# A change to a kernel

A Trainium2 kernel in raw Bass. Each change is traced through the code before it is run; then its result is given, and at the end why.

## The inputs

From the reference program:

~~~python
kernel_name = 'mk_adaln_d1_jaxref_r8_967b26'
~~~

The reference program's inputs, by name, type and shape:

~~~text
L0_attn_x: float32 [1, 2048, 128]
L0_attn_w_qkv: float32 [384, 128]
L0_attn_w_gated: float32 [128, 128]
L0_attn_w_proj: float32 [128, 128]
L0_attn_gn_weight: float32 [128]
L0_attn_gn_bias: float32 [128]
L0_ffn_weight_q: int8 [128, 128]
L0_ffn_weight_scale: float32 [128]
L0_ffn_bias: float32 [128]
L0_c: float32 [1, 128]
L0_wmod: float32 [128, 768]
~~~

## The kernel

This version passes the check below. Parts that the changes do not touch are left out, as marked.

~~~python
from contextlib import ExitStack
import numpy as np
import concourse.bass as bass
from concourse import mybir
F32 = mybir.dt.float32
BF16 = mybir.dt.bfloat16
I32 = mybir.dt.int32
ALU = mybir.AluOpType
ACT = mybir.ActivationFunctionType
AX = mybir.AxisListType
P = 128
T = 2048
C = 128
H, D = 16, 8
L = 32
NJ = P // L
NG = H // NJ
TILES = T // P
GT = 2
GROUPS = TILES // GT
GW = GT * P
NC = GW // L
SLOTS = NC + 1
# ... lines 24 to 27 left out
WIDTHS = dict(ident=P, ropec=TILES * 2 * D, ropes=TILES * 2 * D, mask=P, qdec=L, vdec=H, jmask=NJ, kmask=L,
# ... lines 29 to 33 left out
CONSTS = _n
def constants():
# ... lines 36 to 40 left out
    scale = ((half + 0.4 * D) / (1.4 * D))[None, :].astype(np.float64) ** ((t - T // 2) / 512.0)[:, None]
# ... lines 42 to 44 left out
    ropec = np.stack([table(cos * scale, cos * scale), table(cos / scale, cos / scale)], axis=1)
    ropes = np.stack([table(-sin * scale, sin * scale), table(-sin / scale, sin / scale)], axis=1)
    by_tile = lambda a: a.reshape(TILES, P, 2 * D).transpose(1, 0, 2).reshape(P, TILES * 2 * D)
    p = np.arange(P)
    pos = np.arange(L)
    head_of = p // D
    j, s = p // L, p % L
    head = NJ * np.arange(NG)[None, :] + j[:, None]
    mask = (pos[None, None, :] >= s[:, None, None]) * gamma[head][:, :, None] ** (-float(L)) * D ** -0.5
    c = {
# ... lines 55 to 58 left out
        "qdec": gamma[head_of][:, None] ** pos[None, :],
        "vdec": gamma[None, :] ** (L - p % L)[:, None],
        "jmask": (head_of % NJ)[:, None] == np.arange(NJ)[None, :],
        "kmask": ((head_of % NJ)[:, None] == (pos // D)[None, :]) * D ** -0.5,
        "decay": np.where(np.arange(SLOTS)[None, :] == 0, 0.0, gamma[head_of][:, None] ** float(L)),
# ... lines 64 to 66 left out
def build(nc, x, wqkv, wgate, wproj, gnw, gnb, wq8, wscale, fbias, cvec, wmod, consts, out):
    with ExitStack() as ctx:
        def sb(name, shape, dt=F32):
            return ctx.enter_context(nc.sbuf_tensor(name, shape, dt))
        def sem(name):
            return ctx.enter_context(nc.semaphore(name))
        X = sb("X", [P, TILES, C])
        K = sb("K", [P, CONSTS])
# ... lines 75 to 77 left out
        Wmod = sb("Wmod", [C, 6 * C])
# ... lines 79 to 82 left out
        const = {k: K[:, a:b] for k, (a, b) in AT.items()}
        ones = sb("ones", [P, P])
        expo = sb("expo", [P, GT])
        silu_c = sb("silu_c", [C, 1])
        silu_b = sb("silu_b", [C, P])
        mcol = sb("mcol", [C, 2])
        mrow = sb("mrow", [P, 4, C])
# ... lines 90 to 93 left out
        cb1 = sb("cb1", [P, C])
        WpG = sb("WpG", [C, C])
        gscale = sb("gscale", [P, C])
        gbias = sb("gbias", [P, C])
# ... lines 98 to 102 left out
        st1 = sb("st1", [P, TILES, 6])
        mv1 = sb("mv1", [P, TILES, 2])
        ve1 = sb("ve1", [P, TILES])
        rs1 = sb("rs1", [P, TILES])
        XN = sb("XN", [P, 2, GT, C])
        HT = sb("HT", [C, 2, GW])
        SG = sb("SG", [C, T])
# ... lines 110 to 113 left out
        QT = sb("QT", [C, 2, GW])
        QG = sb("QG", [C, 2, NG, GW])
        KX = sb("KX", [C, 2, NC, NJ, L])
        VX = sb("VX", [P, 2, NC, NG, L])
        VB = sb("VB", [P, 2, GT, NJ, C])
        AM = sb("AM", [P, 3, NJ * P])
        KV = sb("KV", [C, 2, L, SLOTS])
        SC = sb("SC", [C, 2, L, SLOTS])
        DEC = sb("DEC", [C, L, SLOTS])
        Y = sb("Y", [C, T])
        gst = sb("gst", [C, GROUPS, 6])
        gmv = sb("gmv", [C, 2])
        ge2 = sb("ge2", [C, 2])
        ghead = sb("ghead", [C, 2])
        gsq = sb("gsq", [C, 1])
        gve = sb("gve", [C, 1])
        grs = sb("grs", [C, 1])
# ... lines 131 to 144 stand in the diff
        xs = sb("xs", [P, TILES])
        rx = sb("rx", [P, TILES])
        U = sb("U", [P, 2, GT, C])
        rbias = sb("rbias", [P, 2])
        XQ = sb("XQ", [C, 2, GW], BF16)
        OUT = sb("OUT", [P, 2, GT, C])
        def bank(name):
            return ctx.enter_context(nc.psum_tensor(name, [P, 512], F32))
        pH = bank("pH")
        pQ = [bank("pQ0"), bank("pQ1")]
        pR = bank("pR")
# ... lines 156 to 167 stand in the diff
        qg_zeroed, vb_zeroed, vx_zeroed = sem("qg_zeroed"), sem("vb_zeroed"), sem("vx_zeroed")
        silu_ready, silu_rows = sem("silu_ready"), sem("silu_rows")
        mod_psum, mcol_ready, mrow_ready = sem("mod_psum"), sem("mcol_ready"), sem("mrow_ready")
        mod_step = sem("mod_step")
        gates_ready = sem("gates_ready")
        ln1_stats, ln1_mv, ln1_ve, ln1_rstd = sem("ln1_stats"), sem("ln1_mv"), sem("ln1_ve"), sem("ln1_rstd")
        xn_ready, ht_psum, ht_ready = sem("xn_ready"), sem("ht_psum"), sem("ht_ready")
        qkv_psum, qkv_read = sem("qkv_psum"), sem("qkv_read")
        g_psum, g_ready = sem("g_psum"), sem("g_ready")
        rope_parts, qk_ready, vd_ready = sem("rope_parts"), sem("qk_ready"), sem("vd_ready")
# ... lines 178 to 183 stand in the diff
        y_psum, y_ready, gn_stats = sem("y_psum"), sem("y_ready"), sem("gn_stats")
        gn_step, gn_psum, gn_ve, gn_rstd, gn_ready = (sem("gn_step"), sem("gn_psum"), sem("gn_ve"), sem("gn_rstd"),
                                                      sem("gn_ready"))
# ... lines 187 to 192 stand in the diff
        ffn_psum, out_ready = sem("ffn_psum"), sem("out_ready")
        out_stored = [sem("out_stored0"), sem("out_stored1")]
        x_tiles = x.rearrange("(n p) c -> p n c", p=P)
        out_tiles = out.rearrange("(n p) c -> p n c", p=P)
        block = ctx.enter_context(nc.Block())
        @block.sync
        def _(sp):
# ... lines 200 to 209 stand in the diff
            sp.dma_start(Gn[:, 0:1], gnw).then_inc(out_weights_loaded, 16)
            sp.dma_start(Gn[:, 1:2], gnb).then_inc(out_weights_loaded, 16)
            sp.dma_start(Frow[:, 0, :], wscale.partition_broadcast(P)).then_inc(out_weights_loaded, 16)
            sp.dma_start(Frow[:, 1, :], fbias.partition_broadcast(P)).then_inc(out_weights_loaded, 16)
            def spread_v(g):
                b = g % 2
                sp.wait_ge(vd_ready, GT * (g + 1))
                if g >= 2:
                    sp.wait_ge(kv_psum, g - 1)
                for m in range(NJ):
                    rows = slice(L * m, L * m + L)
# ... lines 221 to 227 stand in the diff
                    rows = slice(L * q, L * q + L)
# ... lines 229 to 240 stand in the diff
            for g in range(GROUPS):
                sp.wait_ge(out_ready, GT * (g + 1))
                sp.dma_start(out_tiles[:, GT * g:GT * g + GT, :], OUT[:, g % 2, :, :]).then_inc(out_stored[g % 2], 16)
            for b in range(2):
                sp.wait_ge(out_stored[b], 16 * (GROUPS // 2))
        @block.gpsimd
        def _(pool):
            pool.memset(ones[:], 1.0)
# ... lines 249 to 255 stand in the diff
                pool.tensor_scalar(ve[:, t], mv[:, t, 1], LN_EPS, None, ALU.add).then_inc(ve_ready, 1)
                pool.wait_ge(ve_ready, k)
                pool.tensor_tensor(rs[:, t], ve[:, t], expo[:], ALU.pow).then_inc(rs_ready, 1)
            def add_rotations(g):
                for i in range(GT):
                    n = GT * g + i
                    pool.wait_ge(rope_parts, 2 * (n + 1))
                    if g >= 2:
                        pool.wait_ge(kv_psum, g - 1)
# ... lines 265 to 273 stand in the diff
                    reciprocal_root(mv1, ve1, rs1, g + 1, ln1_mv, GT * (g + 2), ln1_ve, ln1_rstd, g + 2)
# ... lines 275 to 305 stand in the diff
                act.wait_ge(ht_psum, g + 1)
                if g >= 2:
                    act.wait_ge(g_psum, g - 1)
                act.activation(HT[:, b, :], pH[:, 0:GW], ACT.Identity, bias=mcol[:, 0:1], scale=mcol[:, 1:2])\
                    .then_inc(ht_ready, 1)
            def gate_in(g):
                act.wait_ge(g_psum, g + 1)
                act.activation(SG[:, GW * g:GW * g + GW], pH[:, GW:2 * GW], ACT.Silu).then_inc(g_ready, 1)
            def spread_k(g):
                act.wait_ge(consts_loaded, 16)
                act.wait_ge(kt_psum, g + 1)
                if g >= 2:
                    act.wait_ge(a_psum, GT * (g - 1))
                for j in range(NJ):
                    act.activation(KX[:, g % 2, :, j, :], pK[:, 0:GW].rearrange("p (n t) -> p n t", t=L), ACT.Copy,
                                   scale=const["jmask"][:, j:j + 1])\
                        .then_inc(kx_ready, 1)
            def spread_v(g):
                b = g % 2
                act.wait_ge(vx_zeroed, 1)
                act.wait_ge(vd_ready, GT * (g + 1))
                if g >= 2:
                    act.wait_ge(y_psum, g - 1)
                src = VD[:, b].rearrange("p i (q c) -> p i q c", q=NG)
                for m in range(NJ):
                    for j in range(NJ):
                        act.copy(VX[L * j:L * j + L, b, m::NJ, :, D * j:D * j + D],
                                 src[L * m:L * m + L, :, :, D * j:D * j + D]).then_inc(vx_ready, 1)
            def keep_y(g):
                act.wait_ge(y_psum, g + 1)
                act.copy(Y[:, GW * g:GW * g + GW], pY[:, 0:GW]).then_inc(y_ready, 1)
# ... lines 337 to 345 stand in the diff
                if g + 2 < GROUPS:
                    norm_in(g + 2)
                if g + 1 < GROUPS:
                    spread_v(g + 1)
                if g + 2 < GROUPS:
# ... lines 351 to 360 stand in the diff
                if g >= 2:
                    act.wait_ge(u_psum, g - 1)
                for i in range(GT):
# ... lines 364 to 381 stand in the diff
                dve.wait_ge(x_loaded[g], 16)
                for i in range(GT):
                    n = GT * g + i
                    dve.bn_stats(st1[:, n, :], X[:, n, :]).then_inc(ln1_stats, 1)
                for i in range(GT):
                    n = GT * g + i
                    dve.wait_ge(ln1_stats, n + 1)
                    dve.bn_aggr(mv1[:, n, :], st1[:, n, :]).then_inc(ln1_mv, 1)
            def ln1_apply(g):
                dve.wait_ge(ln1_rstd, g + 1)
                if g >= 2:
                    dve.wait_ge(ht_psum, g - 1)
                for i in range(GT):
                    n = GT * g + i
                    dve.tensor_scalar(XN[:, g % 2, i, :], X[:, n, :], mv1[:, n, 0:1], rs1[:, n:n + 1],
                                      ALU.subtract, ALU.mult).then_inc(xn_ready, 1)
            ropec = const["ropec"].rearrange("p (n a d) -> p n a d", n=TILES, a=2)
            ropes = const["ropes"].rearrange("p (n a r i) -> p n a r i", n=TILES, a=2, r=2)
            def rope(g, i):
                b = g % 2
                dve.wait_ge(consts_loaded, 16)
                n = GT * g + i
                ps = pQ[n % 2]
                dve.wait_ge(qkv_psum, n + 1)
                if n >= 2:
                    dve.wait_ge(qk_ready, n - 1)
                dve.tensor_tensor(T1[:, n % 2, :].rearrange("p (a h d) -> p a h d", a=2, h=H),
                                  ps[:, 0:2 * C].rearrange("p (a h d) -> p a h d", a=2, h=H),
                                  ropec[:, n, :, None, :].to_broadcast([P, 2, H, D]), ALU.mult)\
                    .then_inc(rope_parts, 1)
                for a in range(2):
                    src = ps[:, C * a:C * a + C].rearrange("p (h r i) -> p h r i", h=H, r=2)
                    ins = dve.tensor_tensor(
                        T2[:, n % 2, C * a:C * a + C].rearrange("p (h r i) -> p h r i", h=H, r=2),
                        src[:, :, ::-1, :], ropes[:, n, a, None, :, :].to_broadcast([P, H, 2, D // 2]), ALU.mult)
                ins.then_inc(rope_parts, 1)
                if i == 0 and g >= 2:
                    dve.wait_ge(vb_loaded[b], 16 * NJ * (g // 2))
                    dve.wait_ge(vx_ready, NJ * NJ * (g - 1))
                dve.tensor_tensor(VD[:, b, i, :].rearrange("p (h d) -> p h d", h=H),
                                  ps[:, 2 * C:3 * C].rearrange("p (h d) -> p h d", h=H),
                                  const["vdec"][:, :, None].to_broadcast([P, H, D]), ALU.mult)\
# ... lines 424 to 434 stand in the diff
                    dve.wait_ge(y_psum, g - 1)
                if g == 0:
                    dve.memset(KV[:, 0, :, 0:1], 0.0).then_inc(kv_ready, 1)
                else:
                    dve.wait_ge(states_ready, g)
                    dve.tensor_copy(KV[:, b, :, 0], SC[:, 1 - b, :, NC]).then_inc(kv_ready, 1)
                dve.wait_ge(kv_psum, g + 1)
                dve.tensor_tensor(KV[:, b, :, 1:SLOTS].rearrange("p e n -> p n e"),
                                  pR[:, GW:2 * GW].rearrange("p (n e) -> p n e", e=L),
                                  const["kmask"][:, None, :].to_broadcast([C, NC, L]), ALU.mult).then_inc(kv_ready, 1)
                dve.wait_ge(kv_ready, 2 * (g + 1))
                dve.tensor_tensor_scan(SC[:, b].rearrange("p e n -> p (e n)"), DEC[:].rearrange("p e n -> p (e n)"),
                                       KV[:, b].rearrange("p e n -> p (e n)"), 0.0, ALU.mult, ALU.add)\
                    .then_inc(states_ready, 1)
            def mask_scores(n):
# ... lines 450 to 452 left out
                dve.tensor_tensor(AM[:, n % 3, :].rearrange("p (m t) -> p m t", m=NJ),
                                  pA[n % 2][:].rearrange("p (m t) -> p m t", m=NJ),
                                  const["mask"][:, None, :].to_broadcast([P, NJ, P]), ALU.mult).then_inc(a_ready, 1)
            def group_stats(g):
                dve.wait_ge(y_ready, g + 1)
                dve.bn_stats(gst[:, g, :], Y[:, GW * g:GW * g + GW]).then_inc(gn_stats, 1)
            def gates():
                dve.wait_ge(mrow_ready, 1)
                raw = mrow[:, ::3, :]
                dve.scalar_tensor_tensor(gate_abs[:], raw, -1.0, raw, ALU.mult, ALU.max).then_inc(mod_step, 1)
                dve.tensor_scalar(gate_sgn[:], raw, 0.0, 2.0, ALU.is_ge, ALU.mult).then_inc(mod_step, 1)
                dve.tensor_scalar(cb1[:], mrow[:, 2, :], 1.0, None, ALU.add).then_inc(mod_step, 1)
# ... lines 465 to 469 left out
                dve.scalar_tensor_tensor(gate[:], gate_sgn[:], -1.0, gate_big[:], ALU.add, ALU.mult)\
                    .then_inc(mod_step, 1)
            def gated_weights():
                dve.wait_ge(mod_step, 8)
                dve.tensor_tensor(WpG[:], Wp[:], gate[:, 0, :], ALU.mult).then_inc(gates_ready, 1)
                dve.tensor_tensor(gbias[:], Frow[:, 1, :], gate[:, 1, :], ALU.mult).then_inc(gates_ready, 1)
                dve.tensor_tensor(gscale[:], Frow[:, 0, :], gate[:, 1, :], ALU.mult).then_inc(mod_step, 1)
                dve.wait_ge(mod_step, 9)
                dve.tensor_tensor(wf[:], wf0[:], gscale[:], ALU.mult).then_inc(mod_step, 1)
            def split_weights(k):
                part, rest, after = [(0, wf, wf1), (1, wf1, wf2), (2, wf2, None)][k]
                dve.wait_ge(mod_step, 10 + 2 * k)
                ins = dve.tensor_copy(wpart[:, part, :], rest[:])
                if after is None:
                    ins.then_inc(gates_ready, 1)
                else:
                    ins.then_inc(mod_step, 1)
# ... lines 487 to 492 stand in the diff
            dve.tensor_scalar(silu_b[:], silu_b[:], silu_c[:, 0:1], None, ALU.mult).then_inc(silu_rows, 1)
# ... lines 494 to 513 stand in the diff
                    decay_q(g + 1)
                for i in range(1, GT):
                    mask_scores(GT * g + i)
                if g + 1 < GROUPS:
                    states(g + 1)
                if g + 3 < GROUPS:
                    ln1(g + 3)
                if g + 2 < GROUPS:
                    for i in range(GT):
                        rope(g + 2, i)
                if g + 3 < GROUPS:
                    ln1_apply(g + 3)
# ... lines 526 to 533 left out
            group_stats(GROUPS - 1)
            dve.wait_ge(gn_stats, GROUPS)
# ... lines 536 to 538 left out
            dve.scalar_tensor_tensor(ge2[:, 1:2], gmv[:, 0:1], gmv[:, 0:1], gmv[:, 1:2], ALU.mult, ALU.add)\
                .then_inc(gn_step, 1)
            dve.wait_ge(gn_psum, 1)
            dve.tensor_copy(ghead[:], pR[:, 0:2]).then_inc(gn_step, 1)
            dve.wait_ge(gn_step, 3)
            dve.tensor_tensor(gsq[:], ghead[:, 0:1], ghead[:, 0:1], ALU.mult).then_inc(gn_step, 1)
            dve.wait_ge(gn_step, 4)
            dve.scalar_tensor_tensor(gve[:], ghead[:, 1:2], LN_EPS, gsq[:], ALU.add, ALU.subtract).then_inc(gn_ve, 1)
            dve.wait_ge(gn_rstd, 1)
            dve.tensor_tensor(gA[:], Gn[:, 0:1], grs[:], ALU.mult).then_inc(gn_ready, 1)
            dve.wait_ge(gn_ready, 1)
# ... lines 550 to 622 stand in the diff
                for i in range(GT):
                    ins = pe.transpose(pH[:, P * i:P * i + P], XN[:, g % 2, i, :], ident)
                ins.then_inc(ht_psum, 1)
            def project_qkv(g, i):
                n = GT * g + i
                pe.wait_ge(weights_loaded, 32)
                pe.wait_ge(ht_ready, g + 1)
                if n >= 2:
                    pe.wait_ge(vd_ready, n - 1)
                pe.matmul(pQ[n % 2][:, 0:3 * C], HT[:, g % 2, P * i:P * i + P], Wqkv[:], start=True, stop=True)\
                    .then_inc(qkv_psum, 1)
            def project_gate(g):
                pe.matmul(pH[:, GW:2 * GW], Wg[:], HT[:, g % 2, :], start=True, stop=True).then_inc(g_psum, 1)
            def transpose_qk(g):
                b = g % 2
                if g >= 1:
                    pe.wait_ge(kv_ready, 2 * g)
                    pe.wait_ge(kx_ready, NJ * g)
                for i in range(GT):
                    pe.wait_ge(qk_ready, GT * g + i + 1)
                    ins = pe.transpose(pR[:, P * i:P * i + P], QK[:, b, i, 0:C], ident)
                ins.then_inc(qt_psum, 1)
                for i in range(GT):
                    ins = pe.transpose(pK[:, P * i:P * i + P], QK[:, b, i, C:2 * C], ident)
                ins.then_inc(kt_psum, 1)
# ... lines 648 to 654 stand in the diff
                        ins = pe.matmul(pR[ch, GW + P * i:GW + P * i + P], QK[:, b, i, C + L * q:C + L * q + L],
                                        VB[:, b, i, :, ch], start=True, stop=True)
                ins.then_inc(kv_psum, 1)
            def scores(g, i):
                b, n = g % 2, GT * g + i
                if n >= 2:
                    pe.wait_ge(a_ready, n - 1)
                for m in range(NJ):
                    t = slice(P * i + L * m, P * i + L * m + L)
                    ins = pe.matmul(pA[n % 2][:, P * m:P * m + P],
                                    KX[:, b, NJ * i + m, :, :].rearrange("p j s -> p (j s)"), QG[:, b, :, t],
                                    start=True, stop=True)
                ins.then_inc(a_psum, 1)
            def times_v(g, i):
                b, n = g % 2, GT * g + i
                pe.wait_ge(a_ready, n + 1)
                for m in range(NJ):
                    k = NJ * i + m
                    for q in range(NG):
                        ins = pe.matmul(pY[L * q:L * q + L, L * k:L * k + L], VX[:, b, k, q, :],
                                        AM[:, n % 3, P * m + L * q:P * m + L * q + L],
                                        start=(k == 0), stop=False, skip_group_check=True)
                ins.then_inc(y_partial, 1)
            def times_states(g):
                b = g % 2
                for k in range(NC):
                    for q in range(NG):
# ... lines 682 to 731 stand in the diff
                    pe.wait_ge(xq_ready, g - 1)
# ... lines 733 to 738 stand in the diff
                for i in range(GT):
                    for w in range(3):
                        ins = pe.matmul(pF[b][:, P * i:P * i + P], XQ[:, b, P * i:P * i + P], wpart[:, w, :],
# ... lines 742 to 752 stand in the diff
    a = {k: np.asarray(v) for k, v in inputs.items()}
    order = np.arange(C).reshape(H, D // 2, 2).transpose(0, 2, 1).reshape(C)
    rows = np.concatenate([order, C + order, 2 * C + np.arange(C)])
    arrays = {
        "x": a["L0_attn_x"].reshape(T, C),
        "wqkv": a["L0_attn_w_qkv"][rows].T,
# ... lines 759 to 766 left out
        "wmod": a["L0_wmod"],
        "consts": constants(),
# ... lines 769 to 776 left out
~~~

## The check

Each version is built for the chip and then run in the instruction-level simulator with its race detector on. The run must end, and the outputs must be finite and agree with the reference within bounds. A version can fail by a data race, a semaphore race, a deadlock, NaN or inf, wrong values, a read of memory that it has not written, or a refusal by the build. The simulator fills memory that was never written with NaN and refuses most reads of bytes that still belong to an earlier tile.

## Change 1, to the kernel above

~~~diff
--- before.py
+++ after.py
@@ -131,14 +131,16 @@
         gA = sb("gA", [C, 1])
         gmA = sb("gmA", [C, 1])
         gB = sb("gB", [C, 1])
-        TY = sb("TY", [C, 2, GW])
-        OT = sb("OT", [C, 2, GW])
+        TY = sb("TY", [C, 4, GW])
+        OT = sb("OT", [C, 4, GW])
         X2 = sb("X2", [P, 4, GT, C])
         XB = sb("XB", [P, 4, GT, C])
         st2 = sb("st2", [P, TILES, 6])
         mv2 = sb("mv2", [P, TILES, 2])
         ve2 = sb("ve2", [P, TILES])
         rs2 = sb("rs2", [P, TILES])
+        nb2 = sb("nb2", [P, TILES])
+        Z = sb("Z", [P, 2, GT, C])
         ZC = sb("ZC", [P, 2, GT, C])
         H2 = sb("H2", [P, 2, GT, C])
         am = sb("am", [P, TILES])
@@ -156,12 +158,14 @@
         pK = bank("pK")
         pA = [bank("pA0"), bank("pA1")]
         pY = bank("pY")
-        pP = [pA[0], pA[1]]
+        pP = [pA[0], pA[1], pY, pH]
         pU = [pR, pK]
         pF = [pQ[0], pQ[1]]
         x_loaded = [sem(f"x_loaded{g}") for g in range(GROUPS)]
         consts_loaded = sem("consts_loaded")
+        ident_loaded = sem("ident_loaded")
         mod_loaded = sem("mod_loaded")
+        mod_rows_loaded = sem("mod_rows_loaded")
         weights_loaded = sem("weights_loaded")
         out_weights_loaded = sem("out_weights_loaded")
         dve_set = sem("dve_set")
@@ -178,6 +182,7 @@
         qt_psum, qt_ready, kt_psum, kx_ready = sem("qt_psum"), sem("qt_ready"), sem("kt_psum"), sem("kx_ready")
         qg_loaded = [sem("qg_loaded0"), sem("qg_loaded1")]
         vb_loaded = [sem("vb_loaded0"), sem("vb_loaded1")]
+        qg_spread = sem("qg_spread")
         vx_ready = sem("vx_ready")
         kv_psum, kv_ready, states_ready = sem("kv_psum"), sem("kv_ready"), sem("states_ready")
         a_psum, a_ready, y_partial = sem("a_psum"), sem("a_ready"), sem("y_partial")
@@ -187,6 +192,7 @@
         ty_ready, ot_ready, proj_psum, x2_ready = sem("ty_ready"), sem("ot_ready"), sem("proj_psum"), sem("x2_ready")
         xb_ready = sem("xb_ready")
         ln2_stats, ln2_mv, ln2_ve, ln2_rstd = sem("ln2_stats"), sem("ln2_mv"), sem("ln2_ve"), sem("ln2_rstd")
+        nb2_ready = sem("nb2_ready")
         z_ready, zc_ready, h2_ready = sem("z_ready"), sem("zc_ready"), sem("h2_ready")
         amax_ready, xs_ready, rx_ready = sem("amax_ready"), sem("xs_ready"), sem("rx_ready")
         u_ready, u_psum, xq_ready = sem("u_ready"), sem("u_psum"), sem("xq_ready")
@@ -200,10 +206,14 @@
             def load_x(g):
                 sp.dma_start(X[:, GT * g:GT * g + GT, :], x_tiles[:, GT * g:GT * g + GT, :]).then_inc(x_loaded[g], 16)
             load_x(0)
+            sp.dma_start(K[:, 0:P], consts[:, 0:P]).then_inc(ident_loaded, 16)
             sp.dma_start(Wqkv[:], wqkv).then_inc(weights_loaded, 16)
             load_x(1)
+            sp.dma_start(K[:, P:CONSTS], consts[:, P:CONSTS]).then_inc(consts_loaded, 16)
             sp.dma_start(Wg[:], wgate).then_inc(weights_loaded, 16)
-            for g in range(2, GROUPS):
+            load_x(2)
+            sp.dma_start(Wmod[:, 2 * C:6 * C], wmod[:, 2 * C:6 * C]).then_inc(mod_rows_loaded, 16)
+            for g in range(3, GROUPS):
                 load_x(g)
             sp.dma_start(Wp[:], wproj).then_inc(out_weights_loaded, 16)
             sp.dma_start(W8[:], wq8).then_inc(out_weights_loaded, 16)
@@ -221,7 +231,7 @@
                     sp.dma_start(VB[rows, b, :, m, :], VD[rows, b, :, :]).then_inc(vb_loaded[b], 16)
             def spread_q(g):
                 b = g % 2
-                sp.wait_ge(qt_ready, g + 1)
+                sp.wait_ge(qt_ready, g)
                 if g >= 2:
                     sp.wait_ge(y_psum, g - 1)
                 for q in range(NG):
@@ -229,12 +239,9 @@
                     sp.dma_start(QG[rows, b, q, :], QT[rows, b, :]).then_inc(qg_loaded[b], 16)
             sp.wait_ge(vb_zeroed, 1)
             spread_v(0)
-            sp.wait_ge(qg_zeroed, 1)
-            spread_q(0)
+            spread_v(1)
             for g in range(GROUPS):
                 if g + 1 < GROUPS:
-                    if g == 0:
-                        spread_v(1)
                     spread_q(g + 1)
                 if g + 2 < GROUPS:
                     spread_v(g + 2)
@@ -249,7 +256,7 @@
             pool.memset(expo[:], -0.5)
             pool.memset(rbias[:, 0:1], ROUND)
             pool.memset(rbias[:, 1:2], -ROUND)
-            pool.memset(VB[:], 0.0).then_inc(vb_zeroed, 1)
+            pool.memset(VX[:], 0.0).then_inc(vx_zeroed, 1)
             def reciprocal_root(mv, ve, rs, g, mv_ready, n, ve_ready, rs_ready, k):
                 pool.wait_ge(mv_ready, n)
                 t = slice(GT * g, GT * g + GT)
@@ -265,9 +272,9 @@
                     pool.tensor_tensor(QK[:, g % 2, i, :], T1[:, n % 2, :], T2[:, n % 2, :], ALU.add)\
                         .then_inc(qk_ready, 1)
             reciprocal_root(mv1, ve1, rs1, 0, ln1_mv, GT, ln1_ve, ln1_rstd, 1)
+            reciprocal_root(mv1, ve1, rs1, 1, ln1_mv, GT * 2, ln1_ve, ln1_rstd, 2)
             pool.memset(QG[:], 0.0).then_inc(qg_zeroed, 1)
-            reciprocal_root(mv1, ve1, rs1, 1, ln1_mv, GT * 2, ln1_ve, ln1_rstd, 2)
-            pool.memset(VX[:], 0.0).then_inc(vx_zeroed, 1)
+            pool.memset(VB[:], 0.0).then_inc(vb_zeroed, 1)
             add_rotations(0)
             for g in range(1, GROUPS):
                 if g + 1 < GROUPS:
@@ -275,31 +282,26 @@
                 add_rotations(g)
             pool.wait_ge(gn_ve, 1)
             pool.tensor_tensor(grs[:], gve[:], expo[:, 0:1], ALU.pow).then_inc(gn_rstd, 1)
-            def gated(g):
-                pool.wait_ge(ty_ready, g + 1)
-                if g >= 2:
-                    pool.wait_ge(proj_psum, g - 1)
-                pool.tensor_tensor(OT[:, g % 2, :], TY[:, g % 2, :], SG[:, GW * g:GW * g + GW], ALU.mult)\
-                    .then_inc(ot_ready, 1)
-            gated(0)
-            gated(1)
-            for g in range(GROUPS):
-                reciprocal_root(mv2, ve2, rs2, g, ln2_mv, GT * (g + 1), ln2_ve, ln2_rstd, g + 1)
-                if g + 2 < GROUPS:
-                    gated(g + 2)
-                if g >= 4:
-                    pool.wait_ge(out_ready, GT * (g - 3))
-                pool.tensor_tensor(XB[:, g % 4], X2[:, g % 4], gbias[:, None, :].to_broadcast([P, GT, C]), ALU.add)\
-                    .then_inc(xb_ready, 1)
+            for g in range(GROUPS + 1):
+                if g < GROUPS:
+                    reciprocal_root(mv2, ve2, rs2, g, ln2_mv, GT * (g + 1), ln2_ve, ln2_rstd, g + 1)
+                    if g >= 4:
+                        pool.wait_ge(out_ready, GT * (g - 3))
+                    pool.tensor_tensor(XB[:, g % 4], X2[:, g % 4], gbias[:, None, :].to_broadcast([P, GT, C]),
+                                       ALU.add).then_inc(xb_ready, 1)
+                if g >= 1:
+                    h = g - 1
+                    pool.wait_ge(zc_ready, h + 1)
+                    if h >= 2:
+                        pool.wait_ge(u_ready, GT * (h - 1))
+                    pool.tensor_tensor(H2[:, h % 2], ZC[:, h % 2], mrow[:, 1:2, :].to_broadcast([P, GT, C]), ALU.add)\
+                        .then_inc(h2_ready, 1)
         @block.scalar
         def _(act):
             act.dma_start(Cc[:], cvec).then_inc(mod_loaded, 16)
-            act.dma_start(Wmod[:], wmod).then_inc(mod_loaded, 16)
-            act.dma_start(K[:], consts).then_inc(consts_loaded, 16)
+            act.dma_start(Wmod[:, 0:2 * C], wmod[:, 0:2 * C]).then_inc(mod_loaded, 16)
             act.wait_ge(mod_loaded, 32)
             act.activation(silu_c[:], Cc[:], ACT.Silu).then_inc(silu_ready, 1)
-            act.wait_ge(mod_psum, 1)
-            act.copy(mrow[:], pA[1][:].rearrange("p (a c) -> p a c", a=4)).then_inc(mrow_ready, 1)
             def norm_in(g):
                 b = g % 2
                 act.wait_ge(mcol_ready, 2)
@@ -337,9 +339,11 @@
             norm_in(0)
             gate_in(0)
             norm_in(1)
+            act.wait_ge(mod_psum, 2)
+            act.copy(mrow[:], pA[1][:].rearrange("p (a c) -> p a c", a=4)).then_inc(mrow_ready, 1)
+            spread_v(0)
+            spread_k(0)
             gate_in(1)
-            spread_k(0)
-            spread_v(0)
             for g in range(GROUPS):
                 if g + 1 < GROUPS:
                     spread_k(g + 1)
@@ -351,10 +355,18 @@
                     gate_in(g + 2)
                 keep_y(g)
             def normed_y(g):
-                if g >= 2:
-                    act.wait_ge(ot_ready, g - 1)
-                act.activation(TY[:, g % 2, :], Y[:, GW * g:GW * g + GW], ACT.Identity, bias=gB[:], scale=gA[:])\
+                if g >= 4:
+                    act.wait_ge(ot_ready, g - 3)
+                act.activation(TY[:, g % 4, :], Y[:, GW * g:GW * g + GW], ACT.Identity, bias=gB[:], scale=gA[:])\
                     .then_inc(ty_ready, 1)
+            def normed_x(g):
+                act.wait_ge(nb2_ready, g + 1)
+                if g >= 2:
+                    act.wait_ge(zc_ready, g - 1)
+                for i in range(GT):
+                    n = GT * g + i
+                    act.activation(Z[:, g % 2, i, :], X2[:, g % 4, i, :], ACT.Identity, bias=nb2[:, n:n + 1],
+                                   scale=rs2[:, n:n + 1]).then_inc(z_ready, 1)
             def quantize(g):
                 b = g % 2
                 act.wait_ge(rx_ready, g + 1)
@@ -364,18 +376,24 @@
                     n = GT * g + i
                     act.activation(U[:, b, i, :], H2[:, b, i, :], ACT.Identity, bias=rbias[:, 0:1],
                                    scale=rx[:, n:n + 1]).then_inc(u_ready, 1)
+            def unbias(g):
+                b = g % 2
                 act.wait_ge(u_psum, g + 1)
                 if g >= 2:
                     act.wait_ge(ffn_psum, g - 1)
                 act.activation(XQ[:, b, :], pU[b][:, 0:GW], ACT.Identity, bias=rbias[:, 1:2]).then_inc(xq_ready, 1)
             act.wait_ge(gn_ready, 2)
-            normed_y(0)
-            normed_y(1)
-            normed_y(2)
-            for g in range(GROUPS):
+            for g in range(3):
+                normed_y(g)
+            for g in range(GROUPS + 3):
+                if g < GROUPS:
+                    normed_x(g)
                 if g + 3 < GROUPS:
                     normed_y(g + 3)
-                quantize(g)
+                if 1 <= g <= GROUPS:
+                    quantize(g - 1)
+                if 2 <= g <= GROUPS + 1:
+                    unbias(g - 2)
         @block.vector
         def _(dve):
             def ln1(g):
@@ -424,11 +442,20 @@
                     .then_inc(vd_ready, 1)
             def decay_q(g):
                 dve.wait_ge(qt_psum, g + 1)
-                if g >= 2:
-                    dve.wait_ge(qg_loaded[g % 2], 16 * NG * (g // 2))
+                if g >= 3:
+                    dve.wait_ge(qg_loaded[g % 2], 16 * NG * (g // 2 - (g % 2 == 0)))
                 dve.tensor_tensor(QT[:, g % 2, :].rearrange("p (n t) -> p n t", t=L),
                                   pR[:, 0:GW].rearrange("p (n t) -> p n t", t=L),
                                   const["qdec"][:, None, :].to_broadcast([C, NC, L]), ALU.mult).then_inc(qt_ready, 1)
+            def decay_q_spread(g):
+                dve.wait_ge(qt_psum, g + 1)
+                dve.wait_ge(qg_zeroed, 1)
+                for q in range(NG):
+                    rows = slice(L * q, L * q + L)
+                    dve.tensor_tensor(QG[rows, g % 2, q, :].rearrange("p (n t) -> p n t", t=L),
+                                      pR[rows, 0:GW].rearrange("p (n t) -> p n t", t=L),
+                                      const["qdec"][rows, None, :].to_broadcast([L, NC, L]), ALU.mult)\
+                        .then_inc(qg_spread, 1)
             def states(g):
                 b = g % 2
                 if g >= 2:
@@ -487,6 +514,8 @@
                     dve.wait_ge(mod_step, 11 + 2 * k)
                     dve.tensor_tensor(after[:], rest[:], wpart[:, part, :], ALU.subtract).then_inc(mod_step, 1)
             ln1(0)
+            ln1(1)
+            ln1_apply(0)
             dve.wait_ge(silu_ready, 1)
             dve.memset(silu_b[:], 1.0).then_inc(mod_step, 1)
             dve.wait_ge(mod_step, 1)
@@ -494,20 +523,18 @@
             dve.wait_ge(mod_psum, 1)
             dve.tensor_copy(mcol[:, 0:1], pA[0][:, 0:1]).then_inc(mcol_ready, 1)
             dve.tensor_scalar(mcol[:, 1:2], pA[0][:, 1:2], 1.0, None, ALU.add).then_inc(mcol_ready, 1)
-            ln1_apply(0)
-            ln1(1)
             dve.wait_ge(consts_loaded, 16)
             dve.tensor_copy(DEC[:], const["decay"][:, None, :].to_broadcast([C, L, SLOTS])).then_inc(mod_step, 1)
+            ln1_apply(1)
             for i in range(GT):
                 rope(0, i)
-            ln1_apply(1)
             ln1(2)
-            decay_q(0)
+            rope(1, 0)
+            decay_q_spread(0)
+            rope(1, 1)
+            ln1_apply(2)
             dve.wait_ge(mod_step, 2)
-            for i in range(GT):
-                rope(1, i)
             states(0)
-            ln1_apply(2)
             for g in range(GROUPS):
                 mask_scores(GT * g)
                 if g + 1 < GROUPS:
@@ -550,73 +577,87 @@
             dve.tensor_tensor(gmA[:], ghead[:, 0:1], gA[:], ALU.mult).then_inc(gn_step, 1)
             dve.wait_ge(gn_step, 5)
             dve.tensor_tensor(gB[:], Gn[:, 1:2], gmA[:], ALU.subtract).then_inc(gn_ready, 1)
-            def ln2(g):
+            def gated(g):
+                dve.wait_ge(ty_ready, g + 1)
+                if g >= 4:
+                    dve.wait_ge(proj_psum, g - 3)
+                dve.tensor_tensor(OT[:, g % 4, :], TY[:, g % 4, :], SG[:, GW * g:GW * g + GW], ALU.mult)\
+                    .then_inc(ot_ready, 1)
+            def residual(g):
                 b = g % 4
                 dve.wait_ge(proj_psum, g + 1)
                 if g >= 4:
                     dve.wait_ge(xb_ready, g - 3)
-                    dve.wait_ge(zc_ready, GT * (g - 3))
+                    dve.wait_ge(z_ready, GT * (g - 3))
                 dve.tensor_tensor(X2[:, b], X[:, GT * g:GT * g + GT, :],
-                                  pP[g % 2][:, 0:GW].rearrange("p (i c) -> p i c", i=GT), ALU.add).then_inc(x2_ready, 1)
+                                  pP[b][:, 0:GW].rearrange("p (i c) -> p i c", i=GT), ALU.add).then_inc(x2_ready, 1)
+            def ln2(g):
                 dve.wait_ge(x2_ready, g + 1)
                 for i in range(GT):
-                    dve.bn_stats(st2[:, GT * g + i, :], X2[:, b, i, :]).then_inc(ln2_stats, 1)
+                    dve.bn_stats(st2[:, GT * g + i, :], X2[:, g % 4, i, :]).then_inc(ln2_stats, 1)
                 for i in range(GT):
                     n = GT * g + i
                     dve.wait_ge(ln2_stats, n + 1)
                     dve.bn_aggr(mv2[:, n, :], st2[:, n, :]).then_inc(ln2_mv, 1)
+            def shift(g):
+                t = slice(GT * g, GT * g + GT)
+                dve.wait_ge(ln2_rstd, g + 1)
+                dve.scalar_tensor_tensor(nb2[:, t], mv2[:, t, 0], -1.0, rs2[:, t], ALU.mult, ALU.mult)\
+                    .then_inc(nb2_ready, 1)
             def modulate(g):
-                b = g % 2
-                if g >= 2:
-                    dve.wait_ge(u_ready, GT * (g - 1))
-                for i in range(GT):
-                    n = GT * g + i
-                    dve.scalar_tensor_tensor(ZC[:, b, i, :], X2[:, g % 4, i, :], mv2[:, n, 0:1], cb1[:],
-                                             ALU.subtract, ALU.mult).then_inc(zc_ready, 1)
-                dve.wait_ge(ln2_rstd, g + 1)
-                for i in range(GT):
-                    n = GT * g + i
-                    dve.wait_ge(zc_ready, n + 1)
-                    dve.scalar_tensor_tensor(H2[:, b, i, :], ZC[:, b, i, :], rs2[:, n:n + 1], mrow[:, 1, :],
-                                             ALU.mult, ALU.add).then_inc(h2_ready, 1)
+                dve.wait_ge(z_ready, GT * (g + 1))
+                if g >= 2:
+                    dve.wait_ge(h2_ready, g - 1)
+                dve.tensor_tensor(ZC[:, g % 2], Z[:, g % 2], cb1[:, None, :].to_broadcast([P, GT, C]), ALU.mult)\
+                    .then_inc(zc_ready, 1)
+            def finish(g, i):
+                b, n = g % 2, GT * g + i
+                dve.wait_ge(ffn_psum, g + 1)
+                dve.wait_ge(xb_ready, g + 1)
+                if g >= 2:
+                    dve.wait_ge(out_stored[b], 16 * (g // 2))
+                dve.scalar_tensor_tensor(OUT[:, b, i, :], pF[b][:, P * i:P * i + P], xs[:, n:n + 1],
+                                         XB[:, g % 4, i, :], ALU.mult, ALU.add).then_inc(out_ready, 1)
             def scales(g):
                 t = slice(GT * g, GT * g + GT)
-                dve.wait_ge(h2_ready, GT * (g + 1))
+                dve.wait_ge(h2_ready, g + 1)
                 dve.tensor_reduce(am[:, t], H2[:, g % 2], AX.X, ALU.max, apply_absolute_value=True)\
                     .then_inc(amax_ready, 1)
+                if g >= 2:
+                    finish(g - 2, 0)
                 dve.wait_ge(amax_ready, g + 1)
                 dve.tensor_scalar(xs[:, t], am[:, t], Q_EPS, 1.0 / Q_MAX, ALU.max, ALU.mult).then_inc(xs_ready, 1)
+                if g >= 2:
+                    finish(g - 2, 1)
                 dve.wait_ge(xs_ready, g + 1)
                 dve.reciprocal(rx[:, t], xs[:, t]).then_inc(rx_ready, 1)
-            def finish(g):
-                b = g % 2
-                dve.wait_ge(ffn_psum, g + 1)
-                dve.wait_ge(xb_ready, g + 1)
-                if g >= 2:
-                    dve.wait_ge(out_stored[b], 16 * (g // 2))
-                for i in range(GT):
-                    n = GT * g + i
-                    dve.scalar_tensor_tensor(OUT[:, b, i, :], pF[b][:, P * i:P * i + P], xs[:, n:n + 1],
-                                             XB[:, g % 4, i, :], ALU.mult, ALU.add).then_inc(out_ready, 1)
-            for g in range(GROUPS + 2):
+            for g in range(3):
+                gated(g)
+            for g in range(GROUPS + 3):
+                if g < GROUPS:
+                    residual(g)
+                if 1 <= g <= GROUPS:
+                    modulate(g - 1)
                 if g < GROUPS:
                     ln2(g)
+                if g + 3 < GROUPS:
+                    gated(g + 3)
+                if g < GROUPS:
+                    shift(g)
                 if 1 <= g <= GROUPS:
-                    modulate(g - 1)
                     scales(g - 1)
-                if g >= 2:
-                    finish(g - 2)
+                if g > GROUPS:
+                    for i in range(GT):
+                        finish(g - 3, i)
         @block.tensor
         def _(pe):
             ident = const["ident"]
             pe.wait_ge(mod_loaded, 32)
             pe.wait_ge(silu_ready, 1)
             pe.matmul(pA[0][:, 0:1], Wmod[:, 0:C], silu_c[:], start=True, stop=True)
-            pe.matmul(pA[0][:, 1:2], Wmod[:, C:2 * C], silu_c[:], start=True, stop=True)
-            pe.wait_ge(silu_rows, 1)
-            pe.matmul(pA[1][:], silu_b[:], Wmod[:, 2 * C:6 * C], start=True, stop=True).then_inc(mod_psum, 1)
+            pe.matmul(pA[0][:, 1:2], Wmod[:, C:2 * C], silu_c[:], start=True, stop=True).then_inc(mod_psum, 1)
             def transpose_x(g):
-                pe.wait_ge(consts_loaded, 16)
+                pe.wait_ge(ident_loaded, 16)
                 pe.wait_ge(xn_ready, GT * (g + 1))
                 if g >= 1:
                     pe.wait_ge(g_ready, g)
@@ -648,7 +689,10 @@
             def chunk_states(g):
                 b = g % 2
                 pe.wait_ge(vb_loaded[b], 16 * NJ * (g // 2 + 1))
-                pe.wait_ge(qt_ready, g + 1)
+                if g == 0:
+                    pe.wait_ge(qg_spread, NG)
+                else:
+                    pe.wait_ge(qt_ready, g)
                 for i in range(GT):
                     for q in range(NG):
                         ch = slice(L * q, L * q + L)
@@ -682,50 +726,59 @@
                         ins = pe.matmul(pY[L * q:L * q + L, L * k:L * k + L], SC[:, b, :, k],
                                         QG[:, b, q, L * k:L * k + L], start=False, stop=True, skip_group_check=True)
                 ins.then_inc(y_psum, 1)
-            for g in range(2):
-                transpose_x(g)
-                for i in range(GT):
-                    project_qkv(g, i)
-                project_gate(g)
+            transpose_x(0)
+            for i in range(GT):
+                project_qkv(0, i)
+            project_gate(0)
+            transpose_x(1)
+            pe.wait_ge(mod_rows_loaded, 16)
+            pe.wait_ge(silu_rows, 1)
+            pe.matmul(pA[1][:], silu_b[:], Wmod[:, 2 * C:6 * C], start=True, stop=True).then_inc(mod_psum, 1)
+            project_qkv(1, 0)
             transpose_qk(0)
+            project_qkv(1, 1)
+            project_gate(1)
             chunk_states(0)
             pe.wait_ge(mrow_ready, 1)
             pe.wait_ge(mcol_ready, 2)
             for g in range(GROUPS):
                 b = g % 2
+                if g == 0:
+                    pe.wait_ge(qg_spread, NG)
+                else:
+                    pe.wait_ge(qg_loaded[b], 16 * NG * ((g + 1) // 2 if b else g // 2))
+                pe.wait_ge(kx_ready, NJ * (g + 1))
+                scores(g, 0)
                 if g + 1 < GROUPS:
                     transpose_qk(g + 1)
-                pe.wait_ge(qg_loaded[b], 16 * NG * (g // 2 + 1))
-                pe.wait_ge(kx_ready, NJ * (g + 1))
-                scores(g, 0)
+                scores(g, 1)
                 if g + 2 < GROUPS:
                     transpose_x(g + 2)
-                scores(g, 1)
                 pe.wait_ge(vx_ready, NJ * NJ * (g + 1))
                 if g >= 1:
                     pe.wait_ge(y_ready, g)
                 times_v(g, 0)
-                if g + 1 < GROUPS:
-                    chunk_states(g + 1)
                 if g + 2 < GROUPS:
                     project_qkv(g + 2, 0)
                 times_v(g, 1)
                 if g + 2 < GROUPS:
                     project_qkv(g + 2, 1)
                     project_gate(g + 2)
+                if g + 1 < GROUPS:
+                    chunk_states(g + 1)
                 pe.wait_ge(states_ready, g + 1)
                 times_states(g)
             pe.wait_ge(gn_step, 2)
             pe.matmul(pR[:, 0:2], const["heads"], ge2[:], start=True, stop=True).then_inc(gn_psum, 1)
             def project_out(g):
-                b = g % 2
+                b = g % 4
                 pe.wait_ge(ot_ready, g + 1)
-                if g >= 2:
-                    pe.wait_ge(x2_ready, g - 1)
+                if g >= 4:
+                    pe.wait_ge(x2_ready, g - 3)
                 for i in range(GT):
                     ins = pe.matmul(pP[b][:, P * i:P * i + P], OT[:, b, P * i:P * i + P], WpG[:], start=True, stop=True)
                 ins.then_inc(proj_psum, 1)
-            def feed_forward(g):
+            def transpose_u(g):
                 b = g % 2
                 pe.wait_ge(u_ready, GT * (g + 1))
                 if g >= 2:
@@ -733,6 +786,8 @@
                 for i in range(GT):
                     ins = pe.transpose(pU[b][:, P * i:P * i + P], U[:, b, i, :], ident)
                 ins.then_inc(u_psum, 1)
+            def feed_forward(g):
+                b = g % 2
                 pe.wait_ge(xq_ready, g + 1)
                 if g >= 2:
                     pe.wait_ge(out_ready, GT * (g - 1))
@@ -742,11 +797,15 @@
                                         start=(w == 0), stop=(w == 2))
                 ins.then_inc(ffn_psum, 1)
             pe.wait_ge(gates_ready, 3)
-            project_out(0)
-            for g in range(GROUPS):
-                if g + 1 < GROUPS:
-                    project_out(g + 1)
-                feed_forward(g)
+            for g in range(3):
+                project_out(g)
+            for g in range(GROUPS + 1):
+                if g < GROUPS:
+                    transpose_u(g)
+                if g >= 1:
+                    feed_forward(g - 1)
+                if g + 3 < GROUPS:
+                    project_out(g + 3)
 def kernel(**inputs):
     import concourse.bacc as bacc
     from concourse.bass_utils import run_bass_kernel_spmd as run
~~~

### Trace

1. Hunks in order.
 - Buffers: TY and OT go from 2 to 4 slots; nb2 [P,16] and Z [P,2,GT,C] are new.
 - Banks and semaphores: pP becomes pA0, pA1, pY, pH. New semaphores are ident_loaded, mod_rows_loaded, qg_spread and nb2_ready.
 - SP loads: K is split into the ident columns and the rest; columns 2C:6C of Wmod move to SP under mod_rows_loaded.
 - SP spreads: spread_q waits `qt_ready, g`; spread_q(0) is gone; spread_v(1) comes earlier.
 - Pool: memset order is VX, QG, VB; `gated` moves to DVE; the H2 add arrives on Pool.
 - ACT: the mrow copy waits mod_psum 2; spread_v(0) precedes spread_k(0); normed_y uses 4 slots; normed_x is new; quantize is split into quantize and unbias.
 - DVE: decay_q_spread(0) writes QG directly; the prologue is reordered; the tail becomes residual, modulate, ln2, gated, shift, scales, finish.
 - PE: the mod matmul is split in two; the prologue and main loop are reordered; project_out uses 4 banks; transpose_u and feed_forward are split.

2. Loads. Is each byte written before its read? PE's first two matmuls read Wmod columns 0:2C after `pe.wait_ge(mod_loaded, 32)`, covering Cc and that half. The row matmul waits `mod_rows_loaded, 16` and `silu_rows, 1`. The transposes wait `ident_loaded, 16`; `ident=P` is first in WIDTHS, but the lines that build AT are left out. DVE and ACT readers of the rest of K wait consts_loaded. mod_psum has two increments, both from PE: 1 frees pA0 for mcol and 2 frees pA1 for mrow. These close.

3. QG for group 0. decay_q_spread(0) waits qt_psum 1 and qg_zeroed 1, then writes QG[32q:32q+32, 0, q, :] from pR on the same rows, one PSUM and one SBUF input starting on the same partition. That matches the slots the DMA filled. PE waits `qg_spread, NG` before chunk_states(0) and scores(0,0), which closes both the pR overwrite and the QG read.

4. Shifted counts. decay_q(1) brings qt_ready to 1, so spread_q(1) waiting 1 is right; spread_q(7) waits 7, reached by decay_q(7). chunk_states(g) waits g and agrees. Slot 0 of QG is first DMA-loaded at g=2: PE waits 64*(2//2)=64, which is one spread. Slot 1 at g=1 waits 64*1 and at g=3 64*2. decay_q(4) waits 64*(2-1)=64, spread_q(2) complete, before overwriting QT slot 0. For spread_q(1), the zeroing is ordered because DVE waited qg_zeroed before decay_q(1). Closed.

5. Does the prologue stall? DVE issues ln1(0), ln1(1), ln1_apply(0), then the silu work, ln1_apply(1), rope(0,0), rope(0,1), ln1(2), rope(1,0), decay_q_spread(0), rope(1,1). Pool does both reciprocal_root calls, needing only ln1_mv 2 and 4, then the memsets and add_rotations(0). PE runs transpose_x(1), the row matmul, project_qkv(1,0) (vd_ready 1, ht_ready 2), then transpose_qk(0) (qk_ready 2), which feeds decay_q_spread(0). project_qkv(1,1) needs vd_ready 2, which rope(0,1) gives. ACT's spread_v(0) needs vd_ready 2, and spread_k(0) needs kt_psum 1. None waits on something behind itself.

6. Main loop, g=0: scores(0,0), transpose_qk(1) (kv_ready 2 from states(0), kx_ready NJ), scores(0,1), transpose_x(2) (g_ready 2 from gate_in(1)), times_v(0,0), project_qkv(2,0) (vd_ready 3), times_v(0,1), project_qkv(2,1) (vd_ready 4), chunk_states(1). DVE reaches decay_q(1) after mask_scores(0), and states(1) waits kv_psum 2. Rope(1) already gave vd_ready 4, so moving chunk_states behind project_qkv does not block. At g=3, project_qkv(5,1) asks for vd_ready 10, given by rope(4,1) in DVE trip 2. At g=7 the g+1 and g+2 branches drop out, leaving scores, times_v and times_states. This part closes on the printed lines; lines 526 to 533, at the end of DVE's loop, are left out.

7. Reused banks pY and pH in the tail. project_out(2) writes pY only after ot_ready 3, hence after ACT's normed_y, which follows keep_y(7) in ACT's queue; the Trainium skill describes ACT as strict FIFO, and group_stats also waited for y_ready. pH's last reader is gate_in(7), before keep_y(7). No fault shows there.

8. Tail start. ACT runs `for g in range(3): normed_y(g)`, so ty_ready reaches 3. DVE runs gated(0), gated(1), gated(2) with waits 1, 2, 3, giving ot_ready 3. PE runs project_out(0), (1), (2), so proj_psum becomes 3. PE then stops in transpose_u(0) at u_ready 2.

9. First tail trip on DVE, g=0: residual(0) needs proj_psum 1, which is met. modulate is skipped because g=0. ln2(0) runs and gives ln2_mv 2, so Pool produces rs2 and ln2_rstd 1. Next comes `if g + 3 < GROUPS: gated(g + 3)`, that is gated(3), whose first line is `dve.wait_ge(ty_ready, g + 1)` with g=3: ty_ready >= 4. shift(0) is behind it.

10. Who raises ty_ready to 4? Only normed_y(3), whose slot wait does not apply because 3 < 4. On ACT, trip g=0 issues `normed_x(g)` first and `normed_y(g + 3)` after it. normed_x(0) starts with `act.wait_ge(nb2_ready, g + 1)`: nb2_ready >= 1. Could something else raise nb2_ready? Its only increment is in shift, and shift(0) is on DVE after gated(3).

11. The cycle is therefore: DVE in gated(3) waits for ACT's normed_y(3); that is queued behind normed_x(0); normed_x(0) waits for DVE's shift(0); shift(0) is queued behind gated(3). Values freeze at ty_ready 3 and nb2_ready 0. Could either engine pass its blocked instruction? The Trainium skill (the PSUM page) says ScalarE and VectorE queues are strict FIFO, and the waits themselves sit in each engine's program order. Four slots of TY do not help, because the order of issue is at fault rather than storage.

12. Remaining places, briefly. Pool gets through XB(0), then waits for ln2_mv 4, which needs DVE trip 1. PE remains at u_ready 2, which needs quantize(0) in ACT trip 1. SP waits for out_ready 2. No engine can break the cycle. The H2 handoff has matching counts: h2_ready is g+1 in scales, zc_ready one per group. The finish calls cover 0 to 5 inside scales(2..7), and 6 and 7 in the last two trips.

13. Weighing: the prologue and main loop show no earlier race or wrong count, and the first tail trip blocks on every schedule. The forecast is a deadlock between DVE's gated(3) before shift(0) and ACT's normed_x(0) before normed_y(3).

Verdict before the run: it deadlocks (chance of passing: 2 in 100).

### Result

The version deadlocked.

~~~text
DeadlockException: Deadlock detected!
simulate(): machine quiescent with 60 timeline(s) still parked — deadlock:
  core 0 I-1117: parked on SemWait { wait: SyncWait { sync_type: semaphore, id: 163, ant_name: Some("ty_ready"), wait_mode: sem_ge_imm, wait_value: Some(4), wait_reg: None }, receive_overhead_ns: 7 }
  core 0 I-160: parked on SemWait { wait: SyncWait { sync_type: semaphore, id: 183, ant_name: Some("out_ready"), wait_mode: sem_ge_imm, wait_value: Some(2), wait_reg: None }, receive_overhead_ns: 0 }
  core 0 I-2267: parked on SemWait { wait: SyncWait { sync_type: semaphore, id: 179, ant_name: Some("u_ready"), wait_mode: sem_ge_imm, wait_value: Some(2), wait_reg: None }, receive_overhead_ns: 29 }
[cut]
~~~

## Trying a fix

Steps 9 to 11 found it: I-1117 waits for `ty_ready` 4, DVE's gated(3); the cut message omits ACT's `nb2_ready` wait. I-160's `out_ready` 2 is SP's wait. ACT must issue `normed_y(g + 3)` before `normed_x(g)`, matching DVE's gated-before-shift order.

~~~diff
--- before.py
+++ after.py
@@ -387,8 +387,8 @@
                 normed_y(g)
             for g in range(GROUPS + 3):
+                if g + 3 < GROUPS:
+                    normed_y(g + 3)
                 if g < GROUPS:
                     normed_x(g)
-                if g + 3 < GROUPS:
-                    normed_y(g + 3)
                 if 1 <= g <= GROUPS:
                     quantize(g - 1)
~~~

normed_y(3) has no slot wait, so gated(3) and then shift(0) can proceed. For g from 1 to 4, normed_y(g + 3) waits `ot_ready` g, which earlier gated calls already supply. Traced through the later trips, PE's project_out(3) to project_out(7) arrive before their residuals without a new cycle, and slot guards keep their counts. The remaining risk is a race in the tail that the deadlock hid, or one resting on left-out lines. Chance of passing: 88 in 100.

The patched version passed the check.

The pass confirms that reordering the two ACT calls removes the deadlock, and that no race or wrong value shows behind it in the simulator; the patched version was not run on a chip. It cures the fault and adds no wait. What it gives up: in trips 1 to 4, `normed_x(g)` is queued behind the `ot_ready` wait of `normed_y(g + 3)`. Issuing `shift(g)` before `gated(g + 3)` on DVE would break the same cycle, but that was not tried.

## Why change 1 failed

When two engines wait on each other, the call that raises one side's semaphore may not be queued behind a wait that the other side satisfies only later. The rule comes from the code, with the PSUM page's strict FIFO for ScalarE and VectorE. Before the change `gated` ran on Pool, and ACT's `normed_y(g + 3)` preceded `quantize(g)` with no `normed_x` in front of it. A chip would hang too, because the waits are real semaphore waits in program order (not run).

The trace in hindsight. The forecast was right, and steps 9 to 11 decided it. The message's wait for 4 on `ty_ready` confirms the DVE side, and the waits for 2 on `out_ready` (SP) and on `u_ready` (PE) agree with step 12. The ACT side is not in the printed part of the message; the code gives it.

The counts of step 8 hold: `ty_ready` 3, `ot_ready` 3 and `proj_psum` 3. So does the 64 per spread on `qg_loaded` in step 4.

Step 2 leaned on the left-out lines that build AT, and step 6 on the left-out end of DVE's loop. Reaching the tail settles that the prologue and main loop do not block. The patched version, which differs only by the reorder, passed, and that settles the rest under the simulator.

When a loop on one engine is restructured to run calls several groups ahead, write out the call orders of the engines involved, from trip 0 on, and check that no wait needs a call queued behind another wait that in turn depends on it; extra buffer slots do not cure such a cycle when none of its waits is a slot wait.
